# Back end of the mixture-of-experts stage: the last two layer norms rescheduled across GpSimd, ScalarE and VectorE, with VectorE's steady-state loop unrolled

A Trainium2 kernel in raw Bass, reviewed for correctness before it was run.

## The reference

~~~python
import numpy as np
import jax
import jax.numpy as jnp
def _softmax(x, axis=-1):
    return jax.nn.softmax(x, axis=axis)
def _gelu(x):
    return jax.nn.gelu(x, approximate=True)
def _silu(x):
    return jax.nn.silu(x)
def _sigmoid(x):
    return jax.nn.sigmoid(x)
def _layernorm(x, axis=-1, eps=1e-05):
    m = jnp.mean(x, axis=axis, keepdims=True)
    v = jnp.var(x, axis=axis, keepdims=True)
    return (x - m) / jnp.sqrt(v + eps)
def _scatter_add(tgt, idx, src, axis=0):
    return tgt.at[idx].add(src)
def _segment_sum(src, seg, n):
    return jax.ops.segment_sum(src, seg, n)
kernel_name = 'mk_sandwich_d1_jaxref_r8_8c529c'
def setup_inputs(seed: int=0):
    np.random.seed(seed)
    _w = jnp.asarray
    def _L0_attn_setup():
        import jax, jax.numpy as jnp
        import numpy as np
        B, S, H, NH = (1, 512, 128, 16)
        DH = H // NH
        def _split_heads(x):
            b, s, h = x.shape
            return jnp.transpose(x.reshape(b, s, NH, DH), (0, 2, 1, 3))
        key = jax.random.key(seed)
        ks = jax.random.split(key, 9)
        sc = 0.02
        return {'queries': jax.random.normal(ks[0], (B, S, H), jnp.float32), 'keys': jax.random.normal(ks[1], (B, S, H), jnp.float32), 'values': jax.random.normal(ks[2], (B, S, H), jnp.float32), 'Wq_w': jax.random.normal(ks[3], (H, H), jnp.float32) * sc, 'Wq_b': jax.random.normal(ks[4], (H,), jnp.float32) * sc, 'Wk_w': jax.random.normal(ks[5], (H, H), jnp.float32) * sc, 'Wk_b': jax.random.normal(ks[6], (H,), jnp.float32) * sc, 'Wv_w': jax.random.normal(ks[7], (H, H), jnp.float32) * sc, 'Wv_b': jax.random.normal(ks[8], (H,), jnp.float32) * sc}
    _L0_attn_in = _L0_attn_setup()
    def _L0_ffn_setup():
        import jax, jax.numpy as jnp
        import numpy as np
        D = 128
        H = 4
        HD = D // H
        E = 8
        FF = 512
        CAP_FACTOR = 1.0
        def _ln(x, g, b, eps=1e-05):
            mu = jnp.mean(x, -1, keepdims=True)
            v = jnp.mean((x - mu) ** 2, -1, keepdims=True)
            return (x - mu) * jax.lax.rsqrt(v + eps) * g + b
        def _mha(x, w, b, ow, ob):
            L, N, _ = x.shape
            qkv = x @ w.T + b
            q, k, v = jnp.split(qkv, 3, axis=-1)
            rh = lambda t: t.reshape(L, N, H, HD).transpose(1, 2, 0, 3)
            q, k, v = (rh(q), rh(k), rh(v))
            scores = jnp.einsum('nhld,nhmd->nhlm', q, k) / np.float32(np.sqrt(HD))
            attn = jax.nn.softmax(scores, axis=-1)
            o = jnp.einsum('nhlm,nhmd->nhld', attn, v).transpose(2, 0, 1, 3).reshape(L, N, D)
            return o @ ow.T + ob
        def _moe(x, wg, w1, b1, w2, b2):
            L, N, _ = x.shape
            S = L * N
            cap = int(CAP_FACTOR * S) // E
            xf = x.reshape(S, D)
            gates = jax.nn.softmax(xf @ wg, axis=-1)
            idx = jnp.argmax(gates, axis=-1)
            mask1 = jax.nn.one_hot(idx, E, dtype=x.dtype)
            loc = jnp.sum((jnp.cumsum(mask1, 0) - 1.0) * mask1, -1).astype(jnp.int32)
            keep = loc < cap
            gate_val = jnp.take_along_axis(gates, idx[:, None], -1)[:, 0]
            slot = jnp.where(keep, idx.astype(jnp.int32) * cap + loc, E * cap)
            disp = jnp.zeros((E * cap, D), x.dtype).at[slot].set(xf, mode='drop')
            disp = disp.reshape(E, cap, D)
            h = jnp.einsum('ecd,edf->ecf', disp, w1) + b1[:, None, :]
            y = (jnp.einsum('ecf,efd->ecd', h, w2) + b2[:, None, :]).reshape(E * cap, D)
            out = jnp.where(keep[:, None], gate_val[:, None] * y[jnp.minimum(slot, E * cap - 1)], 0.0)
            return out.reshape(L, N, D)
        key = jax.random.key(seed)
        ks = jax.random.split(key, 8)
        L, N = (128, 16)
        s = 0.02
        return {'x': jax.random.normal(ks[0], (L, N, D), jnp.float32), 'in_proj_w': jax.random.normal(ks[1], (3 * D, D), jnp.float32) * s, 'in_proj_b': jnp.zeros((3 * D,), jnp.float32), 'out_proj_w': jax.random.normal(ks[2], (D, D), jnp.float32) * s, 'out_proj_b': jnp.zeros((D,), jnp.float32), 'ln1_g': jnp.ones((D,), jnp.float32), 'ln1_b': jnp.zeros((D,), jnp.float32), 'ln2_g': jnp.ones((D,), jnp.float32), 'ln2_b': jnp.zeros((D,), jnp.float32), 'wg': jax.random.normal(ks[3], (D, E), jnp.float32) * s, 'w1': jax.random.normal(ks[4], (E, D, FF), jnp.float32) * s, 'b1': jnp.zeros((E, FF), jnp.float32), 'w2': jax.random.normal(ks[5], (E, FF, D), jnp.float32) * s, 'b2': jnp.zeros((E, D), jnp.float32)}
    _L0_ffn_in = _L0_ffn_setup()
    _d = {'L0_attn_queries': _L0_attn_in['queries'], 'L0_attn_keys': _L0_attn_in['keys'], 'L0_attn_values': _L0_attn_in['values'], 'L0_attn_Wq_w': _L0_attn_in['Wq_w'], 'L0_attn_Wq_b': _L0_attn_in['Wq_b'], 'L0_attn_Wk_w': _L0_attn_in['Wk_w'], 'L0_attn_Wk_b': _L0_attn_in['Wk_b'], 'L0_attn_Wv_w': _L0_attn_in['Wv_w'], 'L0_attn_Wv_b': _L0_attn_in['Wv_b'], 'L0_ffn_in_proj_w': _L0_ffn_in['in_proj_w'], 'L0_ffn_in_proj_b': _L0_ffn_in['in_proj_b'], 'L0_ffn_out_proj_w': _L0_ffn_in['out_proj_w'], 'L0_ffn_out_proj_b': _L0_ffn_in['out_proj_b'], 'L0_ffn_ln1_g': _L0_ffn_in['ln1_g'], 'L0_ffn_ln1_b': _L0_ffn_in['ln1_b'], 'L0_ffn_ln2_g': _L0_ffn_in['ln2_g'], 'L0_ffn_ln2_b': _L0_ffn_in['ln2_b'], 'L0_ffn_wg': _L0_ffn_in['wg'], 'L0_ffn_w1': _L0_ffn_in['w1'], 'L0_ffn_b1': _L0_ffn_in['b1'], 'L0_ffn_w2': _L0_ffn_in['w2'], 'L0_ffn_b2': _L0_ffn_in['b2']}
    _x0 = _d['L0_attn_queries']
    _d['L0_attn_queries'] = jax.random.normal(jax.random.fold_in(jax.random.key(seed), 1), (8, 512, 128), dtype=_x0.dtype)
    del _x0
    return _d
def reference(L0_attn_queries, L0_attn_keys, L0_attn_values, L0_attn_Wq_w, L0_attn_Wq_b, L0_attn_Wk_w, L0_attn_Wk_b, L0_attn_Wv_w, L0_attn_Wv_b, L0_ffn_in_proj_w, L0_ffn_in_proj_b, L0_ffn_out_proj_w, L0_ffn_out_proj_b, L0_ffn_ln1_g, L0_ffn_ln1_b, L0_ffn_ln2_g, L0_ffn_ln2_b, L0_ffn_wg, L0_ffn_w1, L0_ffn_b1, L0_ffn_w2, L0_ffn_b2):
    def _L0_attn_ref(queries, keys, values, Wq_w, Wq_b, Wk_w, Wk_b, Wv_w, Wv_b):
        import jax, jax.numpy as jnp
        import numpy as np
        B, S, H, NH = (1, 512, 128, 16)
        DH = H // NH
        def _split_heads(x):
            b, s, h = x.shape
            return jnp.transpose(x.reshape(b, s, NH, DH), (0, 2, 1, 3))
        q = jax.nn.relu(queries @ Wq_w.T + Wq_b)
        k = jax.nn.relu(keys @ Wk_w.T + Wk_b)
        v = jax.nn.relu(values @ Wv_w.T + Wv_b)
        qh, kh, vh = (_split_heads(q), _split_heads(k), _split_heads(v))
        score = jnp.einsum('bhsd,bhtd->bhst', qh, kh) / jnp.sqrt(jnp.float32(DH))
        attn = jax.nn.softmax(score, axis=-1)
        a = jnp.einsum('bhst,bhtd->bhsd', attn, vh)
        a = jnp.transpose(a, (0, 1, 3, 2)).reshape(q.shape[0], q.shape[1], q.shape[2])
        return a + queries
    def _L0_ffn_ref(x, in_proj_w, in_proj_b, out_proj_w, out_proj_b, ln1_g, ln1_b, ln2_g, ln2_b, wg, w1, b1, w2, b2):
        import jax, jax.numpy as jnp
        import numpy as np
        D = 128
        H = 4
        HD = D // H
        E = 8
        FF = 512
        CAP_FACTOR = 1.0
        def _ln(x, g, b, eps=1e-05):
            mu = jnp.mean(x, -1, keepdims=True)
            v = jnp.mean((x - mu) ** 2, -1, keepdims=True)
            return (x - mu) * jax.lax.rsqrt(v + eps) * g + b
        def _mha(x, w, b, ow, ob):
            L, N, _ = x.shape
            qkv = x @ w.T + b
            q, k, v = jnp.split(qkv, 3, axis=-1)
            rh = lambda t: t.reshape(L, N, H, HD).transpose(1, 2, 0, 3)
            q, k, v = (rh(q), rh(k), rh(v))
            scores = jnp.einsum('nhld,nhmd->nhlm', q, k) / np.float32(np.sqrt(HD))
            attn = jax.nn.softmax(scores, axis=-1)
            o = jnp.einsum('nhlm,nhmd->nhld', attn, v).transpose(2, 0, 1, 3).reshape(L, N, D)
            return o @ ow.T + ob
        def _moe(x, wg, w1, b1, w2, b2):
            L, N, _ = x.shape
            S = L * N
            cap = int(CAP_FACTOR * S) // E
            xf = x.reshape(S, D)
            gates = jax.nn.softmax(xf @ wg, axis=-1)
            idx = jnp.argmax(gates, axis=-1)
            mask1 = jax.nn.one_hot(idx, E, dtype=x.dtype)
            loc = jnp.sum((jnp.cumsum(mask1, 0) - 1.0) * mask1, -1).astype(jnp.int32)
            keep = loc < cap
            gate_val = jnp.take_along_axis(gates, idx[:, None], -1)[:, 0]
            slot = jnp.where(keep, idx.astype(jnp.int32) * cap + loc, E * cap)
            disp = jnp.zeros((E * cap, D), x.dtype).at[slot].set(xf, mode='drop')
            disp = disp.reshape(E, cap, D)
            h = jnp.einsum('ecd,edf->ecf', disp, w1) + b1[:, None, :]
            y = (jnp.einsum('ecf,efd->ecd', h, w2) + b2[:, None, :]).reshape(E * cap, D)
            out = jnp.where(keep[:, None], gate_val[:, None] * y[jnp.minimum(slot, E * cap - 1)], 0.0)
            return out.reshape(L, N, D)
        y1 = _ln(x + _mha(x, in_proj_w, in_proj_b, out_proj_w, out_proj_b), ln1_g, ln1_b)
        y2 = _ln(y1 + _moe(y1, wg, w1, b1, w2, b2), ln2_g, ln2_b)
        return y2
    x = L0_attn_queries
    x = x + _layernorm(_L0_attn_ref(_layernorm(x, axis=-1), L0_attn_keys, L0_attn_values, L0_attn_Wq_w, L0_attn_Wq_b, L0_attn_Wk_w, L0_attn_Wk_b, L0_attn_Wv_w, L0_attn_Wv_b), axis=-1)
    x = x + _layernorm(_L0_ffn_ref(_layernorm(x, axis=-1), L0_ffn_in_proj_w, L0_ffn_in_proj_b, L0_ffn_out_proj_w, L0_ffn_out_proj_b, L0_ffn_ln1_g, L0_ffn_ln1_b, L0_ffn_ln2_g, L0_ffn_ln2_b, L0_ffn_wg, L0_ffn_w1, L0_ffn_b1, L0_ffn_w2, L0_ffn_b2), axis=-1)
    return x
_drawn_inputs = setup_inputs
def setup_inputs(seed=0):
    import zlib
    import numpy as np
    out = dict(_drawn_inputs(seed))
    spreads = {'L0_ffn_in_proj_b': (0.0, 0.8),
     'L0_ffn_out_proj_b': (0.0, 0.1),
     'L0_ffn_ln1_g': (1.0, 0.2),
     'L0_ffn_ln1_b': (0.0, 0.1),
     'L0_ffn_ln2_g': (1.0, 0.2),
     'L0_ffn_ln2_b': (0.0, 0.1),
     'L0_ffn_b1': (0.0, 0.8),
     'L0_ffn_b2': (0.0, 0.8)}
    factors = {'L0_attn_keys': 8.0,
     'L0_attn_values': 8.0,
     'L0_attn_Wq_w': 8.0,
     'L0_attn_Wq_b': 8.0,
     'L0_attn_Wk_w': 8.0,
     'L0_attn_Wk_b': 8.0,
     'L0_attn_Wv_w': 8.0,
     'L0_attn_Wv_b': 8.0,
     'L0_ffn_in_proj_w': 8.0,
     'L0_ffn_out_proj_w': 5.873,
     'L0_ffn_wg': 7.622,
     'L0_ffn_w1': 8.0,
     'L0_ffn_w2': 8.0}
    for name, (base, spread) in spreads.items():
        noise = np.random.default_rng([zlib.crc32(name.encode()), seed]).standard_normal(out[name].shape)
        drawn = base * np.exp(spread * noise) if base else spread * noise
        out[name] = jnp.asarray(drawn.astype(out[name].dtype))
    for name, factor in factors.items():
        out[name] = (out[name] * factor).astype(out[name].dtype)
    return out
~~~

## The kernel before

This version passed the check below.

Parts that the change does not touch are left out, as marked.

~~~python
import math
import numpy as np
P = 128
D = 128
B = 8
S = 512
G = S // P
NH, DH = 16, 8
NH2, HD2 = 4, 32
E, FF = 8, 512
E2 = E // 2
FC = FF // P
CAP = B * S // E
T = G * B
QB = 4
NQ = NH * B // QB
TC = S // P
PARTS = 3
PRODUCTS = [(0, 0), (1, 0), (2, 0), (0, 1), (1, 1), (0, 2)]
KROWS = DH * len(PRODUCTS)
SHIFT_ROW = KROWS
KPAD = 96
EPS = 1e-5
IT = NQ // 4
NT = P // 16
QPG = 2
ACT_WEIGHS, POOL_SUMS = [0, 2, 4, 6], [0, 3, 5, 6]
DVE_WEIGHS = [b for b in range(B) if b not in ACT_WEIGHS]
DVE_SUMS = [b for b in range(B) if b not in POOL_SUMS]
def count(of, g, b):
    return len(of) * g + of.index(b) + 1
def four_back(g, b):
    return (g, b - 4) if b >= 4 else (g - 1, b + 4)
# ... lines 34 to 36 left out
class Chain:
# ... lines 38 to 43 left out
    def wait(self):
        if isinstance(self.base, int):
            self.engine.wait_ge(self.sem, self.base + self.n)
        else:
            hold(self.engine, self.sem, self.base + self.n, self.passed)
    def enter(self, i, per):
        self.fixed, self.per, self.base, self.n = self.base + self.n, per, i * per + (self.base + self.n), 0
    def leave(self, times):
        assert self.n == self.per, (self.n, self.per)
        self.base, self.n = self.fixed + times * self.per, 0
def build(nc, x, keys, values, wq, bq, wk, bk, wv, bv, win, bin_, wout, bout,
          ln1g, ln1b, ln2g, ln2b, wg, w1, b1, w2, b2, out):
    from contextlib import ExitStack
    from concourse import mybir
    from concourse.bass import ds as bass_ds
    F32, BF16 = mybir.dt.float32, mybir.dt.bfloat16
    ALU, ACT, AX = mybir.AluOpType, mybir.ActivationFunctionType, mybir.AxisListType
    ADD, SUB, MUL, MAX = ALU.add, ALU.subtract, ALU.mult, ALU.max
    with ExitStack() as ctx:
        def sb(name, shape, dt=F32):
            return ctx.enter_context(nc.sbuf_tensor(name, shape, dt))
        def sem(name):
            return ctx.enter_context(nc.semaphore(name))
        q_dram = nc.dram_tensor("q_parts_dram", (PARTS, P, B * S), BF16, kind="Internal").ap()
        k_dram = nc.dram_tensor("k_rows_dram", (NH, KROWS, S), BF16, kind="Internal").ap()
        a_dram = nc.dram_tensor("attended_dram", (B, NH, DH + 1, S), F32, kind="Internal").ap()
        inv_dram = nc.dram_tensor("inverses_dram", (NH // G, S // D, B, D), F32, kind="Internal").ap()
        ps = ctx.enter_context(nc.psum_tensor("ps", [P, 8, 512], F32))
        X = sb("X", [P, G, B, D])
        XN = sb("XN", [P, G, B, D])
# ... lines 74 to 82 left out
        W = sb("W", [P, E, D])
# ... lines 84 to 99 left out
        def view(space, lo, dims, dt=F32, parts=P):
# ... lines 101 to 103 left out
            if dt != F32:
                v = v.bitcast(dt)
            names = "abcd"[:len(dims)]
            if len(dims) == 1:
                return v
            return v.rearrange(f"p ({' '.join(names)}) -> p {' '.join(names)}", **dict(zip(names[1:], dims[1:])))
        featT = view(space1, 0, [B, S])
        INV = view(space1, 3072, [B, D])
        YT = view(space1, 0, [G, B, P])
        YT_tiles = view(space1, 0, [G, NT, B, 16])
        q_parts = view(space2, 0, [PARTS, B * S], BF16)
        QF, KF, VT = (view(space2, k * 2 * B * P, [2, NT, P]) for k in range(3))
        SE = view(space2, 0, [4, E, D])
        e_sum = view(space2, 4 * E * D, [len(DVE_SUMS), D])
        q_stack = view(space3, 0, [4, QB * S], BF16, KPAD)
        EX = view(space3, 0, [QPG, 16, P])
# ... lines 120 to 123 left out
        ET = view(space4, 0, [QPG, 16, P])
# ... lines 125 to 127 left out
        OT = view(space5, 0, [G, B, P])
# ... lines 129 to 132 left out
        A = view(space6, 0, [G, B, D])
        k_plain = view(space7, 0, [4, S], BF16, KPAD)
        k_shift = view(space7, 1024, [4, S], BF16, KPAD)
        SM = view(space8, 0, [16, P])
# ... lines 137 to 139 left out
        st6p = sb("st6p", [P, B, 6])
        smallp = sb("smallp", [P, 5, B])
        neg_half = sb("neg_half", [P, B])
        v_tmp = sb("v_tmp", [P, TC, D])
# ... lines 144 to 149 left out
        st6 = sb("st6", [P, B, 6])
        small = sb("small", [P, 5, B])
        SC = sb("SC", [P, 2 * G, 16, B])
        PC = sb("PC", [P, 2 * G, 16, B])
# ... lines 154 to 161 left out
        s_bin, s_b1, s_b2, s_rows = sem("in_proj_b_loaded"), sem("b1_loaded"), sem("b2_loaded"), sem("rows_loaded")
        s_passed_pool, s_passed_dve, s_passed_pe, s_passed_act = (sem(f"passed_{n}") for n in ("pool", "dve", "pe", "act"))
        s_const = sem("constants_set")
        s_pc, s_dc = sem("pool_chain"), sem("dve_chain")
# ... lines 166 to 194 left out
        (s_op, s_res, s_n3, s_y1, s_y1l, s_y1t, s_y1c, s_lg, s_lgc, s_oh, s_ge, s_cnt, s_gate) = (sem(n) for n in
            ("out_projected", "residual3_added", "norm3_done", "y1_ready", "y1_last_ready", "y1_turned", "y1T_copied",
             "logits_ready", "logits_copied", "expert_masks_ready", "gate_exp_done", "tokens_counted", "weights_ready"))
        (s_xp, s_wd, s_wa, s_sp, s_sv, s_i4, s_n4, s_aff, s_i5, s_n5, s_y2, s_y2l, s_out) = (sem(n) for n in
            ("experts_done", "weighed_by_dve", "weighed_by_act", "summed_by_pool", "summed_by_dve", "norm4_scale_ready",
             "norm4_done", "affine2_done", "norm5_scale_ready", "norm5_done", "output_ready", "last_output_ready", "output_stored"))
        same = lambda t: t.rearrange("p a b -> p (a b)")
        UNITS = [[(g, b) for g in gs for b in bs] for bs in (range(0, QB), range(QB, B)) for gs in (range(0, 2), range(2, 4))]
        x_tok = x.rearrange("b (g p) f -> g p b f", p=P)
        out_tok = out.rearrange("b (g p) f -> g p b f", p=P)
        def norm_variance(dve, ch, src, st6, small):
            for b in range(B):
                ins = dve.bn_stats(st6[:, b, :], src(b))
            ch.done(ins)
            ch.wait()
            me, m2e, mo, m2o = (st6[:, :, j] for j in (1, 2, 4, 5))
            mean, diff, var = (small[:, j, :] for j in range(3))
            ch.done(dve.tensor_tensor(mean, me, mo, ADD))
            ch.done(dve.tensor_tensor(diff, me, mo, SUB))
            ch.done(dve.tensor_tensor(var, m2e, m2o, ADD))
            ch.wait()
            ch.done(dve.scalar_tensor_tensor(small[:, 4, :], diff, D / 4.0, diff, MUL, MUL))
            ch.done(dve.tensor_scalar(mean, mean, 0.5, None, MUL))
            ch.wait()
            ch.done(dve.tensor_tensor(var, var, small[:, 4, :], ADD))
            ch.wait()
            dve.tensor_scalar(var, var, 1.0 / D, EPS, MUL, ADD).then_inc(s_var, 1)
        def norm_invert(dve, ch, k, small):
            dve.wait_ge(s_sd, k + 1)
            ch.done(dve.reciprocal(small[:, 3, :], small[:, 2, :]))
            ch.wait()
        def norm_apply(dve, src, dst, small, which=range(B)):
            for b in which:
                ins = dve.tensor_scalar(dst(b), src(b), small[:, 0, b:b + 1], small[:, 3, b:b + 1], SUB, MUL)
            return ins
        def norm(dve, ch, k, src, dst):
            norm_variance(dve, ch, src, st6, small)
            norm_invert(dve, ch, k, small)
            return norm_apply(dve, src, dst, small)
        def tiles(t, g):
            return lambda b: t[:, g, b, :]
        LAST1, LAST2, NORM4 = G + 1, G + 2, 2 * G + 2
        LN1 = [G] + [G + 2 + g for g in range(1, G)]
        NORM = 8
        def root(act, k, small=small):
            act.wait_ge(s_var, k + 1)
            act.activation(small[:, 2, :], small[:, 2, :], ACT.Sqrt).then_inc(s_sd, 1)
        def project_q(act, b):
            act.wait_ge(s_qp, b + 1)
# ... lines 244 to 280 left out
        def copy_weights(act, r):
# ... lines 282 to 286 left out
            for e in range(E2 * r, E2 * r + E2):
# ... lines 288 to 291 left out
                if e == 1:
                    root(act, 3)
        def copy_folded(act, r):
            act.wait_ge(s_wu, E2 * (r + 1))
# ... lines 296 to 306 left out
        def pool_norm(pool, ch, src, dst):
            me, m2e, mo, m2o = (st6p[:, :, j] for j in (1, 2, 4, 5))
            mean, diff, var, inv, square = (smallp[:, j, :] for j in range(5))
            ch.done(pool.tensor_tensor(mean, me, mo, ADD))
            ch.done(pool.tensor_tensor(diff, me, mo, SUB))
# ... lines 312 to 347 left out
        def dve_statistics(dve, ready, g, src, tc):
            if tc == 0:
                hold(dve, ready, g + 1, s_passed_dve)
            for b in (2 * tc, 2 * tc + 1):
                ins = dve.bn_stats(st6p[:, b, :], src[:, g, b, :])
            if tc == TC - 1:
                ins.then_inc(s_st, 1)
        def back_end_pool(pool, ch):
# ... lines 356 to 368 left out
            spread(0, 1)
            with pool.Fori(1, G) as g:
                ch.enter(g - 1, 1)
                spread(g, 0)
                spread(g, 1)
                hold(pool, s_n3, g, s_passed_pool)
                ch.done(pool.tensor_tensor(A[:, g - 1], A[:, g - 1], bcast(rows[:, 0, :], B), MUL))
                ch.wait()
                pool.tensor_tensor(A[:, g - 1], A[:, g - 1], bcast(rows[:, 1, :], B), ADD).then_inc(s_y1, 1)
            ch.leave(G - 1)
            pool.wait_ge(s_n2l, 1)
            pool.tensor_tensor(XN[:, G - 1], A[:, G - 1], bcast(rows[:, 4, :], B), ADD).then_inc(s_r3, 1)
            def add_up(g, b):
                if b in DVE_WEIGHS:
                    hold(pool, s_wd, count(DVE_WEIGHS, g, b), s_passed_pool)
                else:
                    hold(pool, s_wa, count(ACT_WEIGHS, g, b), s_passed_pool)
                e = SE[:, b % 4]
                ch.done(pool.tensor_tensor(e[:, 0:4, :], e[:, 0:4, :], e[:, 4:8, :], ADD))
                ch.wait()
                ch.done(pool.tensor_tensor(e[:, 0:2, :], e[:, 0:2, :], e[:, 2:4, :], ADD))
                ch.wait()
                ch.done(pool.tensor_tensor(e[:, 0, :], e[:, 0, :], e[:, 1, :], ADD))
                ch.wait()
                pool.tensor_tensor(A[:, g, b, :], A[:, g, b, :], e[:, 0, :], ADD).then_inc(s_sp, 1)
            def affine(g):
                hold(pool, s_n4, g + 1, s_passed_pool)
                ch.done(pool.tensor_tensor(A[:, g], A[:, g], bcast(rows[:, 2, :], B), MUL))
                ch.wait()
                pool.tensor_tensor(A[:, g], A[:, g], bcast(rows[:, 3, :], B), ADD).then_inc(s_aff, 1)
            def last_residual(g):
                hold(pool, s_n5, g + 1, s_passed_pool)
                pool.tensor_tensor(same(A[:, g]), same(A[:, g]), same(X[:, g]), ADD).then_inc(s_y2, 1)
            def group(g, norm4, norm5):
                for b in POOL_SUMS:
                    add_up(g, b)
                    if b == 5 and norm4:
                        affine(g - 1)
                if norm5:
                    last_residual(g - 2)
            group(0, False, False)
            group(1, True, False)
            with pool.Fori(2, G) as g:
                ch.enter(g - 2, 3 * len(POOL_SUMS) + 1)
                group(g, True, True)
            ch.leave(G - 2)
            last_residual(G - 2)
        EXPERT_BANKS = [4, 6, 2, 0]
        def back_end_pe(pe):
            def turn(src, banks, done):
                for b in range(B):
                    mm = pe.transpose(ps[:, banks + b // 4, (b % 4) * P:(b % 4 + 1) * P], src[:, b, :], ident[:])
                mm.then_inc(done, 1)
            def turn_tokens(g, bank=4):
                if g < G - 1:
                    pe.wait_ge(s_n2, g + 1)
                else:
                    pe.wait_ge(s_n2l, 1)
                turn(A[:, g], bank, s_t)
            def project(g, bank=4):
                pe.wait_ge(s_yt, 2 * g + 2)
                if g >= 2:
                    pe.wait_ge(s_res, g - 1)
                for j, first in ((3, bank + 2), (4, bank)):
                    for half in range(2):
                        mm = pe.matmul(ps[:, first + half, :], wT[:, j, :], same(YT[:, g])[:, half * 512:half * 512 + 512],
                                       start=True, stop=True)
                    mm.then_inc(s_pj, 1)
                pe.wait_ge(s_qkv, 3 * g + 1)
                for t in range(NT):
                    mm = pe.matmul(ps[:, bank + 2 + t // 4, (t % 4) * P:(t % 4 + 1) * P], YT[:, g, t, :],
                                   wT[:, 5, :], start=True, stop=True)
                mm.then_inc(s_pj, 1)
            def scores2(q):
                g, half = q // QPG, q % QPG
                if q >= 1:
                    pe.wait_ge(s_msk, q)
                for t in range(4):
                    for h in range(NH2):
                        rows_h = slice(HD2 * h, HD2 * h + HD2)
                        mm = pe.matmul(ps[:, h, t * P:(t + 1) * P], QF[rows_h, g % 2, 4 * half + t, :],
                                       KF[rows_h, g % 2, 4 * half + t, :], start=True, stop=True)
                mm.then_inc(s_s2, 1)
            def route(g, bank):
                pe.wait_ge(s_y1c, 2 * g + 2)
                for b in range(B):
                    mm = pe.matmul(ps[:, bank, b * E:(b + 1) * E], YT[:, g, b, :], wg_sb[:], start=True, stop=True)
                mm.then_inc(s_lg, 1)
            pe.wait_ge(s_rows, 16 * 6)
# ... lines 458 to 466 left out
            for q in range(2 * G):
# ... lines 468 to 485 left out
                for t in range(4):
                    for h in range(NH2):
                        mm = pe.matmul(ps[HD2 * h:HD2 * h + HD2, 4, t * P:(t + 1) * P],
                                       VT[:, g % 2, 4 * half + t, HD2 * h:HD2 * h + HD2], ET[:, half, 4 * h + t, :],
                                       start=True, stop=True)
                mm.then_inc(s_av, 1)
                if half == 0 and g >= 1:
                    pe.wait_ge(s_y1, g)
                    turn(A[:, g - 1], 6, s_y1t)
                if half == 1:
                    pe.wait_ge(s_ot, q + 1)
                    for b in range(B):
                        mm = pe.matmul(ps[:, 6 + b // 4, (b % 4) * P:(b % 4 + 1) * P], OT[:, g, b, :], wT[:, 6, :],
                                       start=True, stop=True)
                    mm.then_inc(s_op, 1)
                    if g + 2 < G:
# ... lines 502 to 506 left out
            def experts(t):
                bank = EXPERT_BANKS[t % 4]
                for half in range(2):
                    pe.matmul(ps[:, bank + half, :], ones_stack[:], c_stack[:, half * 512:half * 512 + 512],
                              start=True, stop=False)
                    mm = pe.matmul(ps[:, bank + half, :], YT[:, t // B, t % B, :],
                                   W[:].rearrange("p e d -> p (e d)")[:, half * 512:half * 512 + 512],
                                   start=False, stop=True)
                mm.then_inc(s_xp, 1)
            pe.wait_ge(s_cl, 16 * E2)
# ... lines 517 to 529 left out
            pe.wait_ge(s_oh, 1)
            pe.matmul(ps[:, 0, 0:T * E], upper[:], mask1[:], start=True, stop=True)
            pe.matmul(ps[:, 1, 0:T * E], all_ones[:], mask1[:], start=True, stop=True).then_inc(s_cnt, 1)
            pe.wait_ge(s_gate, 1)
            for t in range(3, T):
                if t >= 4:
# ... lines 536 to 538 left out
                    else:
                        pe.wait_ge(s_wa, count(ACT_WEIGHS, g, b))
                experts(t)
        def back_end_act(act):
# ... lines 543 to 573 left out
            for q in range(2 * G):
# ... lines 575 to 585 left out
                if q == 2:
                    root(act, LAST2)
                if half == 0 and g >= 1:
                    copy_y1(g - 1, 6)
                if q + 2 < 2 * G:
                    softmax_exp(q + 2)
                if half == 1:
                    if g + 2 < G:
                        copy_tokens(g + 2)
                        project(g + 2, lambda: root(act, LN1[g]))
                    else:
                        root(act, LN1[g])
                    if g == 0:
                        root(act, LAST1)
                    if g >= 1:
                        copy_logits(g - 1, 5)
            for half in range(2):
                act.wait_ge(s_y1t, G + half)
                act.copy(same(YT[:, G - 1, QB * half:QB * half + QB]), ps[:, half, :]).then_inc(s_y1c, 1)
            copy_logits(G - 1, 0)
            act.wait_ge(s_oh, 1)
            act.activation(gexp[:], lsub[:], ACT.Exp).then_inc(s_ge, 1)
            act.wait_ge(s_gate, 1)
            def weigh(g, b):
                hold(act, s_xp, B * g + b + 1, s_passed_act)
                g4, b4 = four_back(g, b)
                if not (isinstance(g4, int) and g4 < 0):
                    if b4 in POOL_SUMS:
                        hold(act, s_sp, count(POOL_SUMS, g4, b4), s_passed_act)
                    else:
                        hold(act, s_sv, count(DVE_SUMS, g4, b4), s_passed_act)
                bank = EXPERT_BANKS[b % 4]
                for e in range(E):
                    ins = act.activation(SE[:, b % 4, e, :], ps[:, bank + e // 4, (e % 4) * D:(e % 4 + 1) * D],
                                         ACT.Copy, scale=weight[:, bass_ds((g * B + b) * E + e, 1)])
                ins.then_inc(s_wa, 1)
            def apply(g, ready, scale, done, which=range(B)):
                hold(act, ready, g + 1, s_passed_act)
                for b in which:
                    ins = act.activation(A[:, g, b, :], A[:, g, b, :], ACT.Identity, scale=scale[:, 3, b:b + 1],
                                         bias=scale[:, 4, b:b + 1])
                ins.then_inc(done, 1)
            k4 = lambda g: NORM4 + 2 * g
            k5 = lambda g: NORM4 + 2 * g + 1
            def group(g, norm4, norm5):
                for b in ACT_WEIGHS:
                    weigh(g, b)
                    if b == ACT_WEIGHS[0] and norm5:
                        root(act, k5(g - 2), smallp)
                    if b == ACT_WEIGHS[1] and norm4:
                        root(act, k4(g - 1))
                    if b == ACT_WEIGHS[2] and norm4:
                        apply(g - 1, s_i4, small, s_n4)
                if norm5:
                    apply(g - 2, s_i5, smallp, s_n5)
            group(0, False, False)
            group(1, True, False)
            with act.Fori(2, G) as g:
                group(g, True, True)
            root(act, k5(G - 2), smallp)
            apply(G - 2, s_i5, smallp, s_n5)
            root(act, k4(G - 1))
            apply(G - 1, s_i4, small, s_n4, range(0, B, 2))
            root(act, k5(G - 1), smallp)
            apply(G - 1, s_i5, smallp, s_n5, range(0, B, 2))
        def back_end_dve(dve, ch):
            def compact(q):
                hold(dve, s_s2, q + 1, s_passed_dve)
                dve.tensor_tensor(SM[:], ps[:, 0:4, :].rearrange("p a (t f) -> p (a t) f", f=P),
                                  bcast(same_row[:], 16), MUL).then_inc(s_msk, 1)
                hold(dve, s_msk, q + 1, s_passed_dve)
                ch.done(dve.tensor_reduce(SC[:, q], SM[:].rearrange("p a (m n) -> p a m n", n=16), AX.X, ADD))
                ch.wait()
                ch.done(dve.tensor_reduce(mx[:, q], SC[:, q], AX.X, MAX))
                ch.wait()
                dve.tensor_tensor(SC[:, q], SC[:, q], mx[:, q].rearrange("p (a o) -> p a o", o=1).broadcast_to([P, 16, B]),
                                  SUB).then_inc(s_sub, 1)
            def normalise(q):
                hold(dve, s_e2, q + 1, s_passed_dve)
                ch.done(dve.tensor_reduce(sm2[:, q], PC[:, q], AX.X, ADD))
                ch.wait()
                ch.done(dve.reciprocal(sm2[:, q], sm2[:, q]))
                ch.wait()
                dve.tensor_tensor(PC[:, q], PC[:, q], sm2[:, q].rearrange("p (a o) -> p a o", o=1).broadcast_to([P, 16, B]),
                                  MUL).then_inc(s_soft, 1)
            def ln1(g, k):
                hold(dve, s_op, g + 1, s_passed_dve)
                dve.tensor_tensor(same(A[:, g]), ps[:, 6:8, :].rearrange("p a b -> p (a b)"), same(XN[:, g]),
                                  ADD).then_inc(s_res, 1)
                hold(dve, s_res, g + 1, s_passed_dve)
                return norm(dve, ch, k, tiles(A, g), tiles(A, g))
            for q in range(2 * QPG):
                compact(q)
                normalise(q)
            ln1(0, LN1[0]).then_inc(s_n3, 1)
            last = G - 1
            dve.wait_ge(s_r1, G)
            ch.done(norm(dve, ch, LAST1, tiles(A, last), tiles(A, last)))
            ch.wait()
# ... lines 685 to 697 left out
            dve.wait_ge(s_res, G)
            norm_variance(dve, ch, tiles(A, g), st6, small)
            norm_invert(dve, ch, LN1[g], small)
            for lo in (0, QB):
                bs = range(lo, lo + QB)
                half = A[:, g, lo:lo + QB]
                ch.done(norm_apply(dve, tiles(A, g), tiles(A, g), small, bs))
                ch.wait()
                ch.done(dve.tensor_tensor(half, half, bcast(rows[:, 0, :], QB), MUL))
# ... lines 707 to 709 left out
            L = logits[:].rearrange("p (t e) -> p t e", e=E)
# ... lines 711 to 740 left out
            ch.wait()
            ch.done(dve.scalar_tensor_tensor(place[:], place[:], CAP + 0.5, mask1[:], ALU.is_lt, MUL))
            ch.wait()
            dve.tensor_tensor(weight[:].rearrange("p (t e) -> p t e", e=E), place[:].rearrange("p (t e) -> p t e", e=E),
                              over_e(gate), MUL).then_inc(s_gate, 1)
            dve.wait_ge(s_gate, 1)
            def tile(g, b):
                if b in DVE_WEIGHS:
                    hold(dve, s_xp, B * g + b + 1, s_passed_dve)
                    g4, b4 = four_back(g, b)
                    if b4 in POOL_SUMS and not (isinstance(g4, int) and g4 < 0):
                        hold(dve, s_sp, count(POOL_SUMS, g4, b4), s_passed_dve)
                    bank = EXPERT_BANKS[b % 4]
                    dve.tensor_tensor(SE[:, b % 4], ps[:, bank:bank + 2, :].rearrange("p a (e d) -> p (a e) d", d=D),
                                      weight[:, bass_ds((g * B + b) * E, E)].rearrange("p (e o) -> p e o", o=1).broadcast_to([P, E, D]),
                                      MUL).then_inc(s_wd, 1)
            def sum_up(g, b):
                if b in DVE_WEIGHS:
                    hold(dve, s_wd, count(DVE_WEIGHS, g, b), s_passed_dve)
                else:
                    hold(dve, s_wa, count(ACT_WEIGHS, g, b), s_passed_dve)
                ch.done(dve.tensor_reduce(e_sum[:, DVE_SUMS.index(b)], SE[:, b % 4].rearrange("p e d -> p d e"), AX.X, ADD))
                ch.wait()
                dve.tensor_tensor(A[:, g, b, :], A[:, g, b, :], e_sum[:, DVE_SUMS.index(b)], ADD).then_inc(s_sv, 1)
            def shift(small):
                return dve.scalar_tensor_tensor(small[:, 4, :], small[:, 0, :], -1.0, small[:, 3, :], MUL, MUL)
            def variance4(g):
                hold(dve, s_sp, len(POOL_SUMS) * (g + 1), s_passed_dve)
                hold(dve, s_sv, len(DVE_SUMS) * (g + 1), s_passed_dve)
                norm_variance(dve, ch, tiles(A, g), st6, small)
            def scale4(g):
                norm_invert(dve, ch, NORM4 + 2 * g, small)
                shift(small).then_inc(s_i4, 1)
            def variance5(g, others_applied):
                hold(dve, s_aff, g + 1, s_passed_dve)
                if others_applied:
                    hold(dve, s_n5, g, s_passed_dve)
                norm_variance(dve, ch, tiles(A, g), st6p, smallp)
            def scale5(g):
                norm_invert(dve, ch, NORM4 + 2 * g + 1, smallp)
                shift(smallp).then_inc(s_i5, 1)
            def group(g, norm4, norm5):
                for b in range(B):
                    tile(g, b)
                    if b - 1 in DVE_SUMS:
                        sum_up(g, b - 1)
                    if b == 1 and norm5:
                        scale5(g - 2)
                    if b == 2 and norm4:
                        variance4(g - 1)
                    if b == 4 and norm4:
                        scale4(g - 1)
                if B - 1 in DVE_SUMS:
                    sum_up(g, B - 1)
                if norm4:
                    variance5(g - 1, norm5)
            group(0, False, False)
            group(1, True, False)
            with dve.Fori(2, G) as g:
                ch.enter(g - 2, len(DVE_SUMS) + 2 * NORM)
                group(g, True, True)
            ch.leave(G - 2)
            scale5(G - 2)
            g, odd = G - 1, range(1, B, 2)
            variance4(g)
            scale4(g)
            ch.done(norm_apply(dve, tiles(A, g), tiles(A, g), small, odd))
            ch.wait()
            dve.wait_ge(s_n4, G)
            ch.done(dve.tensor_tensor(A[:, g], A[:, g], bcast(rows[:, 2, :], B), MUL))
            ch.wait()
            dve.tensor_tensor(A[:, g], A[:, g], bcast(rows[:, 3, :], B), ADD).then_inc(s_aff, 1)
            variance5(g, True)
            scale5(g)
            ch.done(norm_apply(dve, tiles(A, g), tiles(A, g), smallp, odd))
            ch.wait()
            dve.wait_ge(s_n5, G)
            dve.tensor_tensor(same(A[:, g]), same(A[:, g]), same(X[:, g]), ADD).then_inc(s_y2l, 1)
        block = ctx.enter_context(nc.Block())
        @block.sync
        def _(sp):
            for u, unit in enumerate(UNITS):
                for g, b in (unit[0], unit[QB]):
                    sp.dma_start(X[:, g, b:b + QB], x_tok[g][:, b:b + QB]).then_inc(s_x[u], 16)
            for j, row in enumerate((bq, bk, bv)):
                sp.dma_start(bias_col[:, j:j + 1], row.rearrange("(p o) -> p o", o=1)).then_inc(s_b, 16)
            sp.dma_start(bv_row[:], bv.rearrange("(o f) -> o f", o=1).broadcast_to([P, D])).then_inc(s_bc, 16)
            def load_weights(r):
                es = slice(E2 * r, E2 * r + E2)
                sp.dma_start(w1_sb[r], w1[es].rearrange("e p f -> p e f")).then_inc(s_w12[r], 16)
                if r == 0:
                    sp.dma_start(view(space4, E2 * FF, [E2, FC, D]),
                                 w2[es].rearrange("e (c p) d -> p e c d", p=P)).then_inc(s_w12[r], 16)
                else:
                    for j in (0, 2):
                        sp.dma_start(view(space3, 1024 * (1 + j), [2, FC, D]),
                                     w2[E2 + j:E2 + j + 2].rearrange("e (c p) d -> p e c d", p=P)).then_inc(s_w12[r], 16)
            sp.dma_start(b1_sb[:], b1).then_inc(s_b1, 16)
            load_weights(0)
            for j in range(3):
                sp.dma_start(bias_col[:, 3 + j:4 + j], bin_[j * P:(j + 1) * P].rearrange("(p o) -> p o", o=1)).then_inc(s_bin, 16)
            load_weights(1)
            sp.wait_ge(s_ks, 1)
            for r, (_, part) in enumerate(PRODUCTS):
                sp.dma_start(k_dram[:, r * DH:(r + 1) * DH, :].rearrange("h d t -> h d t"),
# ... lines 846 to 891 left out
            store_q(0)
            sp.wait_ge(s_kst, 16 * len(PRODUCTS))
            sp.wait_ge(s_const, 8)
            sp.wait_ge(s_qst[0], 16)
# ... lines 896 to 907 left out
            def slot(i, kk, last):
# ... lines 909 to 916 left out
                if not last or kk < 3:
                    sp.wait_ge(s_free, 36 * i + 17 + 9 * kk + (1 if last and kk == 2 else 3))
                    load_shift((kk + 1) % 2, (kk + 1) % 4)
            def group(g):
                for c in range(8):
                    if c == 1 and not (isinstance(g, int) and g == 0):
# ... lines 923 to 927 left out
                    slot(2 * g + c // 4, c % 4, isinstance(g, int) and g == G - 1 and c >= 4)
            group(0)
            with sp.Fori(1, G - 1) as g:
                group(g)
            group(G - 1)
            sp.wait_ge(s_pve, NQ)
            store_attended(NH - 1, 1, 1)
# ... lines 935 to 939 left out
        def _(pool):
# ... lines 941 to 1008 left out
            def slot(i, kk, last):
                if not last or kk < 3:
                    split_max(36 * i + 9 * (kk + 1) + 8, (kk + 1) % 2)
                if kk % 2 == 0 and not (last and kk == 2):
                    if not (isinstance(i, int) and 4 * i + kk == 0):
                        hold(pool, s_pv, 4 * i + kk, s_passed_pool)
                    pick_v(2 * i + kk // 2 + 1, (kk // 2 + 1) % 2)
            def group(g):
                for c in range(8):
                    slot(2 * g + c // 4, c % 4, isinstance(g, int) and g == G - 1 and c >= 4)
                    if not (isinstance(g, int) and g == 0):
# ... lines 1020 to 1023 left out
                        if c == 7:
                            pool_input(pool, ch, g - 1)
            group(0)
            with pool.Fori(1, G - 1) as g:
                ch.enter(g - 1, 46)
                group(g)
            ch.leave(G - 2)
            group(G - 1)
            back_end_pool(pool, ch)
        def ring(n):
            return ps[:, 2 * (n % 2):2 * (n % 2) + 2, :]
        col_bank = lambda u: 4 + u % 3
        PV = 7
        @block.tensor
        def _(pe):
# ... lines 1039 to 1049 left out
            pe.wait_ge(s_kvtc, 1)
            pe.matmul(ps[:, 4, :], wT[:, 1, :], kvT[:, 0, :], start=True, stop=True).then_inc(s_kp, 1)
            for c in range(TC):
                mm = pe.matmul(ps[:, 5, c * P:(c + 1) * P], kvT[:, 1, c * P:(c + 1) * P], wT[:, 2, :],
                               start=True, stop=True)
            mm.then_inc(s_vp, 1)
            def turn_unit(u):
# ... lines 1057 to 1060 left out
            def project_half(half):
                for b in range(QB * half, QB * half + QB):
                    pe.wait_ge(s_xtc, b + 1)
                    pe.matmul(ps[:, b % QB, :], wT[:, 0, :], featT[:, b, :], start=True, stop=True).then_inc(s_qp, 1)
            turn_unit(0)
            turn_unit(1)
# ... lines 1067 to 1077 left out
            def score_rows(n, quad_buf, bb, pair, waits):
                if waits is not None:
                    pe.wait_ge(s_free, waits)
                for j in range(2):
                    lo = bb * S + (2 * pair + j) * P
                    mm = pe.matmul(ring(n)[:, j, :], q_stack[:, quad_buf, lo:lo + P], k_plain[:, quad_buf, :],
                                   start=True, stop=True)
                mm.then_inc(s_full, 1)
            def turn_max(n, par, waits, split):
# ... lines 1087 to 1090 left out
            def score_columns(u, quad_buf, tc, bb, waits):
                if waits is not None:
                    pe.wait_ge(s_pr, waits)
                pe.matmul(ps[:, col_bank(u), :], k_shift[:, quad_buf, tc * P:(tc + 1) * P],
                          q_stack[:, quad_buf, bb * S:(bb + 1) * S], start=True, stop=True).then_inc(s_sc, 1)
            def multiply_v(par, head_par, tc):
                for bb in range(QB):
# ... lines 1098 to 1152 left out
            for kk in range(4):
                slot(0, kk, False)
            with pe.Fori(1, IT - 1) as i:
                for kk in range(4):
                    slot(i, kk, False)
            for kk in range(4):
                slot(IT - 1, kk, True)
            back_end_pe(pe)
        @block.scalar
        def _(act):
# ... lines 1163 to 1168 left out
            act.dma_start(w_in[:, 6, :], wout).then_inc(s_w, 16)
            root(act, 0)
            act.wait_ge(s_wt, 1)
            act.copy(wT[:].rearrange("p j f -> p (j f)"),
                     ps[:, 4:6, :].rearrange("p a b -> p (a b)")[:, 0:7 * P]).then_inc(s_wtc, 1)
            act.wait_ge(s_kvt, 1)
            act.copy(kvT, ps[:, 6:8, :]).then_inc(s_kvtc, 1)
            root(act, 1)
            act.wait_ge(s_b, 16 * 3)
            act.wait_ge(s_kp, 1)
            act.activation(k_rest[:, 0], ps[:, 4, :], ACT.Relu, bias=bias_col[:, 1:2]).then_inc(s_kpe, 1)
            def project_half(half):
# ... lines 1181 to 1185 left out
                if half == 0:
                    root(act, 2)
                for b in range(QB * half + QB - 2, QB * half + QB):
                    project_q(act, b)
# ... lines 1190 to 1211 left out
            for kk in range(4):
                slot(0, kk, False)
            with act.Fori(1, IT - 1) as i:
                for kk in range(4):
                    slot(i, kk, False)
            for kk in range(4):
                slot(IT - 1, kk, True)
            back_end_act(act)
        @block.vector
        def _(dve):
# ... lines 1222 to 1283 left out
            def slot(i, kk, last, between):
                n = 17 + 9 * kk
                for tc in range(TC):
# ... lines 1287 to 1297 left out
                    if between:
                        between(tc)
            def group(g):
                first = isinstance(g, int) and g == 0
                for c in range(8):
# ... lines 1303 to 1316 left out
NAMES = ["L0_attn_queries", "L0_attn_keys", "L0_attn_values", "L0_attn_Wq_w", "L0_attn_Wq_b", "L0_attn_Wk_w",
# ... lines 1318 to 1320 left out
def kernel(**inputs):
# ... lines 1322 to 1326 left out
    for name in NAMES:
        a = np.ascontiguousarray(inputs[name])
        arrays[f"in_{name}"] = a
        args.append(nc.dram_tensor(f"in_{name}", a.shape, mybir.dt.from_np(a.dtype), kind="ExternalInput").ap())
    args.append(nc.dram_tensor("out_0", (B, S, D), mybir.dt.float32, kind="ExternalOutput").ap())
# ... lines 1332 to 1335 left out
~~~

## The change

The change moves the statistics of the final norm (norm 5) of token group g-2 into the middle of group g. VectorE then no longer waits at the end of each group for GpSimd's affine step. ScalarE takes the two square roots back to back and applies norm 5 mid-group and norm 4 at the group's end; GpSimd swaps its affine and residual steps to match. VectorE's loop becomes plain Python, and the tail computes norm 4 of the last group next to norm 5 of the one before, so that their square-root round trips overlap.

~~~diff
--- before.py
+++ after.py
@@ -401,12 +401,12 @@
                 pool.tensor_tensor(same(A[:, g]), same(A[:, g]), same(X[:, g]), ADD).then_inc(s_y2, 1)
             def group(g, norm4, norm5):
                 for b in POOL_SUMS:
                     add_up(g, b)
-                    if b == 5 and norm4:
-                        affine(g - 1)
-                if norm5:
-                    last_residual(g - 2)
+                    if b == 5 and norm5:
+                        last_residual(g - 2)
+                if norm4:
+                    affine(g - 1)
             group(0, False, False)
             group(1, True, False)
             with pool.Fori(2, G) as g:
                 ch.enter(g - 2, 3 * len(POOL_SUMS) + 1)
@@ -629,24 +629,24 @@
             k5 = lambda g: NORM4 + 2 * g + 1
             def group(g, norm4, norm5):
                 for b in ACT_WEIGHS:
                     weigh(g, b)
-                    if b == ACT_WEIGHS[0] and norm5:
+                    if b == ACT_WEIGHS[1] and norm5:
                         root(act, k5(g - 2), smallp)
                     if b == ACT_WEIGHS[1] and norm4:
                         root(act, k4(g - 1))
-                    if b == ACT_WEIGHS[2] and norm4:
-                        apply(g - 1, s_i4, small, s_n4)
-                if norm5:
-                    apply(g - 2, s_i5, smallp, s_n5)
+                    if b == ACT_WEIGHS[2] and norm5:
+                        apply(g - 2, s_i5, smallp, s_n5)
+                if norm4:
+                    apply(g - 1, s_i4, small, s_n4)
             group(0, False, False)
             group(1, True, False)
             with act.Fori(2, G) as g:
                 group(g, True, True)
-            root(act, k5(G - 2), smallp)
+            root(act, k5(G - 2))
+            root(act, k4(G - 1), smallp)
+            apply(G - 1, s_i4, small, s_n4, range(0, B, 2))
             apply(G - 2, s_i5, smallp, s_n5)
-            root(act, k4(G - 1))
-            apply(G - 1, s_i4, small, s_n4, range(0, B, 2))
             root(act, k5(G - 1), smallp)
             apply(G - 1, s_i5, smallp, s_n5, range(0, B, 2))
         def back_end_dve(dve, ch):
             def compact(q):
@@ -773,40 +773,41 @@
                 shift(small).then_inc(s_i4, 1)
             def variance5(g, others_applied):
                 hold(dve, s_aff, g + 1, s_passed_dve)
                 if others_applied:
-                    hold(dve, s_n5, g, s_passed_dve)
+                    dve.wait_ge(s_n5, g)
                 norm_variance(dve, ch, tiles(A, g), st6p, smallp)
             def scale5(g):
                 norm_invert(dve, ch, NORM4 + 2 * g + 1, smallp)
                 shift(smallp).then_inc(s_i5, 1)
-            def group(g, norm4, norm5):
+            def group(g, norm4, norm5, others_applied=False):
                 for b in range(B):
                     tile(g, b)
                     if b - 1 in DVE_SUMS:
                         sum_up(g, b - 1)
                     if b == 1 and norm5:
-                        scale5(g - 2)
+                        variance5(g - 2, others_applied)
                     if b == 2 and norm4:
                         variance4(g - 1)
+                    if b == 3 and norm5:
+                        scale5(g - 2)
                     if b == 4 and norm4:
                         scale4(g - 1)
                 if B - 1 in DVE_SUMS:
                     sum_up(g, B - 1)
-                if norm4:
-                    variance5(g - 1, norm5)
             group(0, False, False)
             group(1, True, False)
-            with dve.Fori(2, G) as g:
-                ch.enter(g - 2, len(DVE_SUMS) + 2 * NORM)
-                group(g, True, True)
-            ch.leave(G - 2)
-            scale5(G - 2)
+            for g in range(2, G):
+                group(g, True, True, g > 2)
             g, odd = G - 1, range(1, B, 2)
             variance4(g)
-            scale4(g)
+            variance5(g - 1, True)
+            norm_invert(dve, ch, NORM4 + 2 * G - 3, small)
+            shift(small).then_inc(s_i4, 1)
             ch.done(norm_apply(dve, tiles(A, g), tiles(A, g), small, odd))
             ch.wait()
+            norm_invert(dve, ch, NORM4 + 2 * G - 2, smallp)
+            shift(smallp).then_inc(s_i5, 1)
             dve.wait_ge(s_n4, G)
             ch.done(dve.tensor_tensor(A[:, g], A[:, g], bcast(rows[:, 2, :], B), MUL))
             ch.wait()
             dve.tensor_tensor(A[:, g], A[:, g], bcast(rows[:, 3, :], B), ADD).then_inc(s_aff, 1)
~~~

## The check

The check is the build for the chip, then a run in the instruction-level simulator with its race detector on. The run must end, and the outputs must be finite and agree with the reference within bounds. The ways it can end:

A. it passes
B. a data race: two accesses to the same memory (SBUF, PSUM or DRAM) that nothing orders, a PSUM bank conflict among them
C. a semaphore race: a wait that different increments can meet, or an increment or clear that is not ordered with a wait and can change what the wait sees
D. deadlock or hang: instructions wait on each other for ever, whether the build finds the cycle, the simulator stops, or the run times out
E. NaN or inf turns up in an output or on the way
F. wrong values: finite, but they differ from the reference by more than the check allows
G. a read of memory that was never written or still holds another tile's data, or an access out of bounds
H. the build refuses the kernel: no space, an operand or instruction that the hardware rules do not allow, or a check of the builder such as low-precision accumulation
I. the chip stops the program with an error

## The review, before the run

With G = 4, `NORM4` is 10. ACT_WEIGHS = 0,2,4,6; POOL_SUMS = 0,3,5,6; DVE_SUMS = 1,2,4,7.

**Square-root handshake (`s_var`, `s_sd`).** VectorE's variances in order:
- v4(0) raises `s_var` to 11, v5(0) to 12, v4(1) to 13, v5(1) to 14, v4(2) to 15.
- In the tail, v4(3) raises it to 16, v5(2) to 17, v5(3) to 18.

ScalarE's roots use k = 10 (`small`), 11 (`smallp`), 12, 13, 14. The tail has `root(act, k5(G - 2))`, k = 15 on `small`, then `root(act, k4(G - 1), smallp)`, k = 16, then 17 on `smallp`. The swapped names match the swapped order. VectorE's inversions use k = 15 on `small`, 16 on `smallp` and 17. Safe.

**Deadlock.** v5(0) in VectorE's group 2 needs `s_aff` 1, from GpSimd's end of group 1. That needs `s_n4` 1 from ScalarE's end of group 1, which needs `s_i4` 1 from VectorE's group 1. `scale5(0)` needs a root issued after weigh(2,2), whose inputs come from group 1 and PE tile 18. GpSimd's `last_residual(0)` needs `s_n5` 1, issued after weigh(2,4), which needs from GpSimd only the sum (2,0). In the tail both variances precede either inversion, as ScalarE expects. No cycle.

**Chains.** GpSimd's loop still makes 3*4 + 1 = 13 increments per trip. VectorE's chain base is an integer throughout the unrolled code, so dropping `enter`/`leave` is sound. `bass_ds` with integer g was already used by groups 0 and 1.

**`smallp` reuse.** v5(1), v5(2) and v5(3) wait for `s_n5` 1, 2 and 3, so ScalarE's previous reads are finished. Replacing `hold` by `dve.wait_ge(s_n5, g)` is fine with integer g. Safe.

**A tiles.** affine, v5, apply and residual on each A[:, g] are linked by `s_n4`, `s_aff`, `s_i5` and `s_n5`. The final odd/even split touches disjoint tiles.

**`small` reuse.** ScalarE's `apply(g, s_i4, small, s_n4)` reads `scale[:, 3, b:b+1]` and `bias=scale[:, 4, b:b+1]`. VectorE's next `norm_variance` on `small` writes row 4 through `dve.scalar_tensor_tensor(small[:, 4, :], diff, ...)`, before it increments `s_var`. The only thing that tells VectorE the earlier apply is over is the path `s_n4` → GpSimd affine → `s_aff` → `hold(dve, s_aff, ...)` inside `variance5`.
- Group 2: v5(0) waits for `s_aff` 1, then v4(1) writes. Covered.
- Group 3: v5(1) waits for `s_aff` 2, then v4(2) writes. Covered.
- Tail: `variance4(g)` for g = 3 now comes before `variance5(g - 1, True)`, so the wait for `s_aff` 3 comes too late. Formerly v5(2) closed group 3 and stood ahead of it.

What v4(3) does wait for is `s_sp` 16 and `s_sv` 16. The 16th `s_sp` is GpSimd's add_up(3,6), which depends on weigh(3,6) through `s_wa` 16. ScalarE's `apply(2, s_i4, small, s_n4)` is issued after weigh(3,6), and GpSimd waits for `s_n4` 3 only in affine(2), after that `s_sp` increment. `s_sv` is VectorE's own count. `s_xp` 32 comes from PE, which depends only on weighs. The last `s_n5` wait, for 1, covers apply(0).

Nothing therefore orders ScalarE's bias reads of `small[:, 4]` for group 2 before VectorE's write of the same bytes for group 3. The engines run independently and meet only at semaphores (the Trainium skill, "Trainium Architecture — The Big Picture").

The eight bn_stats and GpSimd's adds probably let the apply finish first, so values may come out right. A happens-before race detector still reports the pair. Row 3 is safe: its rewrite follows `s_sd` 16, which ScalarE raises after that apply.

**Shapes, PSUM, numerics.** Unchanged apart from order; no new banks or tiles.

The least trusted place is the tail's `variance4(g)` before `variance5(g - 1, True)`.

Chances: A 8%, B 83%, C 2%, D 3%, E 0.5%, F 2%, G 0.5%, H 0.5%, I 0.5%.

Forecast: B.

## The result

The version failed with a data race.

~~~text
RaceCondition: Single-core race (core 0)
WRITE(small) without proper synchronization with prior op READ(small) which is Activation instruction #854, but this WRITE is only synchronized with Activation instructions through #853.
Prior Instruction I-5399 : ACT Activation out=[dt.float32@space6_set:R[Activation_tmp_5397][[4096, 128], [1, 128]]] in=[dt.float32@space6_set:R[Activation_tmp_5397][[4096, 128], [1, 128]], dt.float32@small_set+32:[[40, 128], [1, 1]], dt.float32@small_set+24:[[40, 128], [1, 1]], 0] func=ActivationFunctionType.Identity 
Current Instruction I-7133 : DVE TensorScalarPtr wait:S[dve_chain]>=208 out=[dt.float32@small_set+32:[[40, 128], [1, 8]]] in=[dt.float32@small_set+8:[[40, 128], [1, 8]], 32, dt.float32@small_set+8:[[40, 128], [1, 8]]] op0=AluOpType.mult reverse0=False op1=AluOpType.mult reverse1=False apply_transpose=False is_tensor_scalar_addr=False is_scalar_tensor_tensor=True is_tensor_tensor_scan=False negate_second_output=False  update:S[dve_chain]++1
~~~

## The repair

A later version passed the same check. Against the failing version:

~~~diff
--- before.py
+++ after.py
@@ -761,18 +761,20 @@
                     hold(dve, s_wa, count(ACT_WEIGHS, g, b), s_passed_dve)
                 ch.done(dve.tensor_reduce(e_sum[:, DVE_SUMS.index(b)], SE[:, b % 4].rearrange("p e d -> p d e"), AX.X, ADD))
                 ch.wait()
                 dve.tensor_tensor(A[:, g, b, :], A[:, g, b, :], e_sum[:, DVE_SUMS.index(b)], ADD).then_inc(s_sv, 1)
             def shift(small):
                 return dve.scalar_tensor_tensor(small[:, 4, :], small[:, 0, :], -1.0, small[:, 3, :], MUL, MUL)
             def variance4(g):
                 hold(dve, s_sp, len(POOL_SUMS) * (g + 1), s_passed_dve)
                 hold(dve, s_sv, len(DVE_SUMS) * (g + 1), s_passed_dve)
+                if g >= 1:
+                    dve.wait_ge(s_n4, g)
                 norm_variance(dve, ch, tiles(A, g), st6, small)
             def scale4(g):
                 norm_invert(dve, ch, NORM4 + 2 * g, small)
                 shift(small).then_inc(s_i4, 1)
             def variance5(g, others_applied):
                 hold(dve, s_aff, g + 1, s_passed_dve)
                 if others_applied:
                     dve.wait_ge(s_n5, g)
                 norm_variance(dve, ch, tiles(A, g), st6p, smallp)
~~~

## Why

**The bytes.** `small` is `[P, 5, B]` with B = 8, so element offset 24 starts row 3 and offset 32 starts row 4. The prior instruction is an Identity activation that reads `small_set+32` and `small_set+24`, one element each. That is `apply` with b = 0: bias `scale[:, 4, b:b+1]`, scale `scale[:, 3, b:b+1]`.

The current instruction writes eight elements at `small_set+32` from `small_set+8` and the constant 32. That is `dve.scalar_tensor_tensor(small[:, 4, :], diff, D / 4.0, diff, MUL, MUL)` in `norm_variance`, with D / 4 = 32. Its printed wait is on `dve_chain`, which orders VectorE only against itself.

**Which pair.** The activation's output address is held in a register, so it lies in ScalarE's `act.Fori(2, G)`; in that loop only `apply(g - 1, s_i4, small, s_n4)` reads these rows of `small`. Its two trips run apply(1) and apply(2).
- Apply(1) is ordered before v4(2): VectorE's group 3 runs v5(1) first, which waits for `s_aff` 2, and affine(1) waits for `s_n4` 2.
- Apply(2) has no such path. The tail calls `variance4(g)` for g = 3 before `variance5(g - 1, True)`, so the wait for `s_aff` 3 comes after the write.

**What v4(3) does wait for.** `s_sp` 16 comes from add_up(3,6), which waits for `s_wa` 16 from weigh(3,6). ScalarE issues apply(2) immediately after weigh(3,6). The tool's wording, synchronised "only … through #853" with the read at #854, fits a path that ends at weigh(3,6)'s last activation. The numbers were not counted out.

**Three orderings went at once.** In the version before:
- v5(2), with its wait for `s_aff` 3, closed VectorE's group 3, ahead of v4(3);
- ScalarE ran apply(2) after weigh(3,4), so the `s_wa` 16 of weigh(3,6) came after it;
- GpSimd ran affine(2) after add_up(3,5), so its wait for `s_n4` 3 stood before the 16th `s_sp`.

The change moved v5 to the next group or the tail, `apply` behind weigh(g,6), and `affine` behind add_up(g,6). By the code, any one of the three left in place would have ordered the pair (not run).

Rows 0 to 2 are not read by `apply`. Row 3 is rewritten only after `s_sd` 16, which ScalarE raises in program order after apply(2). That leaves row 4 exposed.

**The repair.** `dve.wait_ge(s_n4, g)` in `variance4` makes v4(3) wait for `s_n4` 3. ScalarE attaches that increment to the last of apply(2)'s eight activations, so all its reads are finished. This cures the fault: it adds the missing edge between reader and writer. The guard `if g >= 1` skips v4(0), which no earlier apply precedes. For v4(1) and v4(2) the wait repeats what `s_aff` 1 and 2 already imply.

It adds no cycle. Apply(2) needs `s_i4` 3 from `scale4(2)`, which stands earlier in VectorE's code.

The unrolled VectorE loop, `hold` becoming `dve.wait_ge(s_n5, g)`, and the exchanged tensors in the tail's roots do not cause this race; the repair leaves them as they are.

**Not settled.** The run does not show whether the values came out wrong, since it stopped at the race. The message names no loop trip; that comes from the code.

## On a chip

The fault is real on a chip: the Trainium skill ("Trainium Architecture — The Big Picture") says engines run in parallel and synchronise only through semaphores, so VectorE could overwrite a bias in row 4 before ScalarE reads it, giving finite but wrong normalised values for group 2. How often it would happen is not shown; VectorE must first wait for GpSimd's sum (3,6) and run its eight `bn_stats`, which may usually let the apply finish.

## The review in hindsight

The review was right in letter, buffer, row and instruction pair. The deciding step was to ask, for each rewrite of `small` that follows an `apply`, which wait tells VectorE that ScalarE's earlier `apply` is over, and to answer group by group: "Group 2", "Group 3", "Tail". Two trips were covered by `s_aff`; the tail was not.

It then tested the remaining candidates, `s_sp`, `s_sv`, `s_xp` and `s_n5`, instead of stopping at the first missing wait. That narrowed ScalarE's known progress to weigh(3,6), which fits the tool's message. Separating row 3, protected by `s_sd` 16, from row 4 predicted the offset `+32` in the tool's text.

One real gap is small. For the version before, it names only v5(2) as the guard ("Formerly v5(2) closed group 3 and stood ahead of it"). The older places of `apply` before weigh(3,6) and of `affine` before add_up(3,6) would each also have ordered the pair. The review gives the new order of both but does not say that their move removed two further guards.

## What to carry to other kernels

When a schedule moves a step that contains a wait, list every buffer which that wait protected, including those the step itself does not touch. Here the `s_aff` wait inside `variance5`, a step that writes `smallp`, was one of the guards of `small`. Check the epilogue as a trip of its own, because its order may differ from the loop's. Where a scratch tile is rewritten, a direct wait on its last reader's semaphore at the writer stays with the writer when other steps move, though its count must still be checked; a path through a third engine may be lost.
